# A change to a kernel

A Trainium2 kernel in raw Bass. Each change is traced through the code before it is run; then its result is given, and at the end why.

## The inputs

The reference program's inputs, by name, type and shape:

~~~text
r_bottom_output: float32 [512, 128]
ids: int32 [512, 26]
tbl_0: float32 [125000, 128]
tbl_1: float32 [1000, 128]
tbl_2: float32 [1000, 128]
tbl_3: float32 [1000, 128]
tbl_4: float32 [1250, 128]
tbl_5: float32 [1000, 128]
tbl_6: float32 [12500, 128]
tbl_7: float32 [1000, 128]
tbl_8: float32 [12500, 128]
tbl_9: float32 [1250, 128]
tbl_10: float32 [1250, 128]
tbl_11: float32 [1250, 128]
tbl_12: float32 [12500, 128]
tbl_13: float32 [12500, 128]
tbl_14: float32 [12500, 128]
tbl_15: float32 [12500, 128]
tbl_16: float32 [1000, 128]
tbl_17: float32 [1250, 128]
tbl_18: float32 [1000, 128]
tbl_19: float32 [1000, 128]
tbl_20: float32 [1000, 128]
tbl_21: float32 [12500, 128]
tbl_22: float32 [1000, 128]
tbl_23: float32 [12500, 128]
tbl_24: float32 [1250, 128]
tbl_25: float32 [1250, 128]
W_top1: float32 [479, 512]
b_top1: float32 [512]
W_top2: float32 [512, 256]
b_top2: float32 [256]
W_top3: float32 [256, 1]
~~~

## The kernel

This version passes the check below.

~~~python
import concourse.bass as bass
from concourse import mybir
from contextlib import ExitStack
P = 128
B = 512
T = B // P
D = 128
NF = 27
FP = 32
NJ = 4
Q = P // NJ
HALF = NF // 2 + 1
NBLK = 3
H1, H2 = 512, 256
C1, C2 = H1 // P, H2 // P
ONEHOT = [1, 2, 3, 5, 7, 16, 18, 19, 20, 22, 24]
GATHER = [f for f in range(26) if f not in ONEHOT]
NO = len(ONEHOT)
NG = len(GATHER)
CUT = NBLK * 4
TURN_SLOTS = [*range(1, CUT), *range(HALF, HALF + NG + 1 - CUT)]
HOT_SLOTS = [CUT, CUT + 1, NF - 2, NF - 1, *range(HALF + NG + 1 - CUT, NF - 2)]
SLOTS = [0] + [None] * (NF - 1)
for _n, _s in enumerate(TURN_SLOTS):
    SLOTS[_s] = GATHER[_n] + 1
for _n, _s in enumerate(HOT_SLOTS):
    SLOTS[_s] = ONEHOT[_n] + 1
ROWS = [*range(NF), CUT, CUT + 1, NF - 1, NF - 1, CUT + 1]
PAIR_ROWS = {0: [(CUT, 2, (0, 1)), (NF, 2, (0, 1)), (NF + 4, 1, (1,))], 1: [(NF - 2, 2, (0, 1)), (NF + 2, 2, (1, 1))]}
COPIES = {1: (0, 0), 2: (0, 1), 3: (1, 0), 4: (0, 2), 6: (1, 1)}
OP = 125
ORS = [8] * 10 + [10]
OR = max(ORS)
HALF_OF = [r // 2 for r in ORS]
BEFORE = [sum(ORS[:i]) for i in range(NO + 1)]
NPAIRS = (NO + 1) // 2
TB = 4
_cuts = [0, TB, 2 * TB, CUT - 1, NG - 1, NG]
BATCHES = list(zip(_cuts[:-1], _cuts[1:]))
NBT = len(BATCHES)
PACE = {4 + 3 * n: ("hot", n) for n in range(1, NO + 1)}
PACE.update({39: ("gram", 1), 41: ("gram", 2), 43: ("gram", 3), 45: ("gram", 4), 47: ("l1", 1), 49: ("l1", 2),
             51: ("l2", 1), 53: ("gram", 5), 55: ("l1", 3), 57: ("gram", 6), 58: ("l1", 4)})
NBANK = 2
NTBL = 3
NHOT = 3
HR = 8
NPAIR = 3
WARM = 17
GH = 16
NH = Q // GH
GB = GH // 2
GW = HALF
def steps():
    hot = [("hot", i) for i in range(NO)]
    turn = [[("turn", t, n) for n in range(NBT)] for t in range(T)]
    gram = [[("gram", t, h) for h in range(NH)] for t in range(T)]
    l1 = [[("l1", t, g) for g in range(2)] for t in range(T)]
    l2 = [[("l2", t, m) for m in range(C2)] for t in range(T)]
    merge, l3 = ([(layer, t) for t in range(T)] for layer in ("merge", "l3"))
    early = turn[0] + turn[1]
    out = hot[:3]
    for n, x in enumerate(hot[3:]):
        out += early[n:n + 1] + [x]
    out += early[NO - 3:]
    out += [gram[0][0], turn[2][0], gram[0][1], merge[0], gram[1][0], turn[2][1], turn[2][2], gram[1][1]]
    out += [l1[0][0], turn[2][3], turn[2][4], l1[0][1], merge[1], ("bottom", 1), gram[2][0], *l2[0]]
    out += [l1[1][0], l3[0], turn[3][0], gram[2][1], l1[1][1], merge[2], turn[3][1], ("bottom", 2), *l2[1], turn[3][2]]
    out += [l1[2][0], l3[1], turn[3][3], ("column", 2, 2), turn[3][4], l1[2][1]]
    return out + [*gram[3], merge[3], ("bottom", 3), ("rest", T - 1), *l2[2], ("last", T - 1), l3[2], *l2[3], l3[3]]
STEPS = steps()
L1_ENDS = [("l1", t, 1) for t in range(T - 1)] + [("last", T - 1)]
TURNS = [x for x in STEPS if x[0] == "turn"]
TAKERS = ["dve" if x[1:] == (T - 1, 3) else "act" for x in TURNS]
def column(s, row):
    if row < NF:
        c = s if s < row < s + HALF else s + HALF
        return c if c != row else None
    if row < NF + 3:
        return s if ROWS[row] == NF - 1 else s + HALF
    if s == 0:
        return CUT
    return CUT + 1 if s == 1 and ROWS[row] == NF - 1 else None
def pair_place():
    places = []
    for a in range(4):
        for b in range(NBLK):
            for row in range(FP):
                c = column(4 * b + a, row)
                if c is not None:
                    i, j = sorted((SLOTS[ROWS[row]], SLOTS[c]))
                    places.append((FP * a + row, b, i * NF - i * (i + 1) // 2 + j - i - 1))
    return places
def tower(nc, bottom, ids, ids_t, tbls, hot_tbls, w1p, w1b, w2, small, out):
    fp32, fp32r, bf16, i32 = (mybir.dt.float32, mybir.dt.float32r, mybir.dt.bfloat16, mybir.dt.int32)
    ALU = mybir.AluOpType
    ACT = mybir.ActivationFunctionType
    ctx = ExitStack()
    with ctx:
        def sb(name, shape, dt=fp32):
            return ctx.enter_context(nc.sbuf_tensor(name, shape, dt))
        def ps(name, shape):
            return ctx.enter_context(nc.psum_tensor(name, shape, fp32))
        def sem(name):
            return ctx.enter_context(nc.semaphore(name))
        ident = sb("ident", [P, P])
        ids_sb = sb("ids_sb", [P, T, 26], i32)
        emb = sb("emb", [P, 2, NG, D])
        bot_sb = sb("bot_sb", [P, T, P])
        embT = sb("embT", [P, T, Q, NJ, FP])
        z_sb = sb("z_sb", [P, 2, 2, NBLK + 1, NJ, Q])
        place_i = sb("place_i", [P, NBLK + 1, NJ, Q], i32)
        far = sb("far", [P, NBLK, NJ, Q])
        row_no = sb("row_no", [P, NJ, Q])
        main_row = sb("main_row", [P, 1])
        other = sb("other", [P, NBLK, NJ, Q], i32)
        corner = sb("corner", [P, NJ, Q], i32)
        w1p_sb = sb("w1p_sb", [P, NBLK, H1])
        w1b_sb = sb("w1b_sb", [P, H1])
        w2_sb = sb("w2_sb", [P, C1, H2])
        small_sb = sb("small_sb", [P, C1 + 2 * C2])
        b1_sb = small_sb[:, 0:C1]
        b2_sb = small_sb[:, C1:C1 + C2]
        w3_sb = small_sb[:, C1 + C2:]
        h1_sb = sb("h1_sb", [P, C1, P])
        h2_sb = sb("h2_sb", [P, C2, P])
        y_sb = sb("y_sb", [P, T])
        warm_sb = sb("warm_sb", [P, B], bf16)
        row_i = sb("row_i", [P, 2, OR], i32)
        row_f = sb("row_f", [P, 2, OR])
        tbl_sb = sb("tbl_sb", [P, (NTBL - 1) * HR + OR, D])
        upper_sb = sb("upper_sb", [P, HR + OR, D], fp32r)
        lower_sb = sb("lower_sb", [P, HR + OR, D], fp32r)
        ids_bc = sb("ids_bc", [P, NTBL, 2, B], i32)
        hot = sb("hot", [P, (NHOT - 1) * HR + OR, B], fp32r)
        turn_ps = [ps(f"turn_ps{i}", [P, TB * P]) for i in range(NBANK)]
        gram_ps = [ps(f"gram_ps{h}", [P, 2, B]) for h in range(NH)]
        mlp_ps = ps("mlp_ps", [P, 2, B])
        pair_ps = [*gram_ps, mlp_ps]
        h1_pair = [mlp_ps[:, c // 2, c % 2 * P:(c % 2 + 1) * P] for c in range(C1)]
        h1_last = [mlp_ps[:, 0, 0:P], turn_ps[0][:, 0:P], turn_ps[1][:, 0:P], gram_ps[0][:, 0, 0:P]]
        h2_pair = [mlp_ps[:, 1, m * P:(m + 1) * P] for m in range(C2)]
        h2_last = [mlp_ps[:, m, 0:P] for m in range(C2)]
        y_ps = mlp_ps[:, 1, 3 * P:3 * P + 1]
        y_last = turn_ps[0][:, P:P + 1]
        ids_in = sem("ids_in")
        bottom_in = sem("bottom_in")
        bottom_out = sem("bottom_out")
        w1_in, w2_in, small_in = sem("w1_in"), sem("w2_in"), sem("small_in")
        tbl_in = [sem(f"tbl_in{i}") for i in range(NTBL)]
        first_in = sem("first_in")
        idbc_in = [sem(f"idbc_in{i}") for i in range(NTBL)]
        gathered = [[sem(f"gathered{t}_{n}") for n in range(NBT)] for t in range(T)]
        const_set = sem("const_set")
        ident_zero = sem("ident_zero")
        place_set = sem("place_set")
        row_ready = sem("row_ready")
        less_ready = sem("less_ready")
        upper_ready = sem("upper_ready")
        lower_ready = sem("lower_ready")
        hot_ready = sem("hot_ready")
        warm_ready = sem("warm_ready")
        place_ready = sem("place_ready")
        other_ready = sem("other_ready")
        merged = sem("merged")
        z_rest_ready = sem("z_rest_ready")
        z0_ready = sem("z0_ready")
        turn_done = sem("turn_done")
        hot_done = sem("hot_done")
        hot_out = [sem(f"hot_out{n}") for n in range(NPAIR)]
        turn_out = {"act": sem("turn_out_act"), "dve": sem("turn_out_dve")}
        gram_done = sem("gram_done")
        gram_out = {"act": sem("gram_out_act"), "dve": sem("gram_out_dve")}
        l1_done, l2_done, l3_done = sem("l1_done"), sem("l2_done"), sem("l3_done")
        h1_ready = {"act": sem("h1_act"), "dve": sem("h1_dve")}
        h2_ready = {"act": sem("h2_act"), "dve": sem("h2_dve")}
        y_out = sem("y_out")
        stored = sem("stored")
        block = ctx.enter_context(nc.Block())
        def wait_copied(eng, bank, whole=True):
            n = len(range(bank, NPAIRS, NPAIR))
            eng.wait_ge(hot_out[bank], n + (whole and (NPAIRS - 1) % NPAIR == bank))
        def block_of(i, places, r):
            return (i - NO) % places * HR + r
        def blocks(i, places, r, n):
            first = block_of(i, places, r)
            return slice(first, first + n)
        def wait_turned(eng, u):
            e = TAKERS[u]
            eng.wait_ge(turn_out[e], sum(TAKERS[v] == e for v in range(u + 1)))
        def wait_features(eng, t):
            last = TURNS.index(("turn", t, NBT - 1))
            for e in ("act", "dve"):
                n = sum(TAKERS[v] == e for v in range(last + 1))
                if n:
                    eng.wait_ge(turn_out[e], n)
            if t == 0:
                for bank in range(NPAIR):
                    wait_copied(eng, bank, whole=False)
                eng.wait_ge(bottom_out, 1)
        def take_turn(eng, copy, x):
            u = TURNS.index(x)
            s0, s1 = BATCHES[x[2]]
            eng.wait_ge(turn_done, u + 1)
            src = turn_ps[u % NBANK][:, 0:(s1 - s0) * P].rearrange("p (s j q) -> p j q s", s=s1 - s0, j=NJ)
            first = TURN_SLOTS[s0]
            dst = embT[:, x[1], :, :, first:first + s1 - s0].rearrange("p q j s -> p j q s")
            copy(dst, src).then_inc(turn_out[TAKERS[u]], 1)
        def take_gram(eng, copy, t, h, quadrants, who):
            eng.wait_ge(gram_done, t * NH + h + 1)
            if h == 0 and t >= 2:
                eng.wait_ge(l1_done, 2 * (t - 1))
            for j in quadrants:
                for a in range(4):
                    nb = NBLK + (a < 2)
                    own = gram_ps[h][FP * j:FP * (j + 1), :, j % 2 * 2 * GW + a:]
                    own = bass.AP(own.tensor, own.offset, [own.ap[0], [GW, 2], [4, nb], [B, 2], [4 * GW, GB]])
                    dst = z_sb[FP * a:FP * (a + 1), t % 2, :, 0:nb, j, h * GH:(h + 1) * GH]
                    last = copy(dst.rearrange("p w b (k q) -> p w b k q", k=2), own)
            last.then_inc(gram_out[who], 1)
        def merge(dve, t):
            for e in ("act", "dve"):
                dve.wait_ge(gram_out[e], NH * (t + 1))
            part = z_sb[:, t % 2]
            nc.vector.copy_predicated(part[:, 0, 1:NBLK], other[:, 1:NBLK], part[:, 1, 1:NBLK])\
                .then_inc(z_rest_ready, 1)
            nc.vector.copy_predicated(part[:, 0, 0], other[:, 0], part[:, 1, 0]).then_inc(merged, 1)
            dve.wait_ge(merged, t + 1)
            nc.vector.copy_predicated(part[0:2 * FP, 0, 0], corner[0:2 * FP], part[0:2 * FP, 0, NBLK])\
                .then_inc(z0_ready, 1)
        def place_masks(dve):
            dve.wait_ge(place_set, 1)
            for a in range(4):
                quad = slice(FP * a, FP * (a + 1))
                nc.vector.tensor_scalar(far[quad], place_i[quad, 0:NBLK], float(-FP * a - a - HALF // 2), None,
                                        ALU.add).then_inc(place_ready, 1)
                nc.vector.tensor_scalar(row_no[quad], place_i[quad, 0], float(-FP * a), None, ALU.add)\
                    .then_inc(place_ready, 1)
            dve.wait_ge(place_ready, 8)
            nc.vector.tensor_tensor(far[:], far[:], far[:], ALU.mult).then_inc(place_ready, 1)
            nc.vector.tensor_scalar(main_row[:], row_no[:, 0, 0:1], NF + 1.5, None, ALU.is_lt).then_inc(place_ready, 1)
            nc.vector.tensor_scalar(corner[:], row_no[:], NF + 2.5, None, ALU.is_gt)
            dve.wait_ge(place_ready, 10)
            nc.vector.tensor_scalar(other[:], far[:], float((HALF // 2 - 1) ** 2) + 0.5, main_row[:, 0:1],
                                    ALU.is_gt, ALU.mult).then_inc(other_ready, 1)
            dve.wait_ge(other_ready, 1)
        def relu(eng, who, out, src, bias):
            if who == "act":
                return nc.scalar.activation(out, src, ACT.Relu, bias=bias)
            return nc.vector.tensor_scalar(out, src, bias, 0.0, ALU.add, ALU.max)
        def h1_place(t):
            return h1_pair if t < T - 1 else h1_last
        def y_place(t):
            return y_ps if t < T - 1 else y_last
        def h1_taker(t, c):
            return ("act", "dve")[c // 2 if t < T - 1 else c % 2]
        def layer1_out(eng, who, t):
            if t == 0:
                eng.wait_ge(small_in, 16)
            for c in range(C1):
                if h1_taker(t, c) == who:
                    eng.wait_ge(l1_done, 2 * t + (c // 2 if t < T - 1 else c) + 1)
                    relu(eng, who, h1_sb[:, c, :], h1_place(t)[c], b1_sb[:, c:c + 1]).then_inc(h1_ready[who], 1)
        def layer2_out(eng, who, t):
            place = h2_pair if t < T - 1 else h2_last
            for m in range(C2):
                if who == ("act" if t < T - 1 or m == 0 else "dve"):
                    eng.wait_ge(l2_done, t + 1 if t < T - 1 else t + m + 1)
                    relu(eng, who, h2_sb[:, m, :], place[m], b2_sb[:, m:m + 1]).then_inc(h2_ready[who], 1)
        @block.sync
        def _(sp):
            def load_rows(i, r0, r1, table, landed):
                sp.dma_start(tbl_sb[:, blocks(i, NTBL, r0, r1 - r0), :], table[:, r0:r1, :]).then_inc(landed, 16)
            def load_table(i):
                a = i % NTBL
                if i >= NTBL:
                    sp.wait_ge(lower_ready, 2 * (i - NTBL + 1))
                sp.dma_start(ids_bc[:, a, 0, :], ids_t[i:i + 1, :].to_broadcast([P, B])).then_inc(idbc_in[a], 16)
                table = hot_tbls[:, BEFORE[i]:BEFORE[i + 1], :]
                if i == 0:
                    load_rows(i, 0, HALF_OF[0], table, first_in)
                    load_rows(i, HALF_OF[0], ORS[0], table, tbl_in[a])
                else:
                    load_rows(i, 0, ORS[i], table, tbl_in[a])
            sp.dma_start(ids_sb[:], ids.rearrange("(p t) f -> p t f", p=P)).then_inc(ids_in, 16)
            load_table(0)
            load_table(1)
            for i in range(2, 5):
                load_table(i)
            sp.dma_start(bot_sb[:], bottom.rearrange("d (t n) -> d t n", t=T)).then_inc(bottom_in, 16)
            for i in range(5, NO):
                load_table(i)
            sp.dma_start(w1p_sb[:], w1p).then_inc(w1_in, 16)
            sp.dma_start(w1b_sb[:], w1b).then_inc(w1_in, 16)
            sp.dma_start(w2_sb[:], w2.rearrange("(k p) n -> p k n", p=P)).then_inc(w2_in, 16)
            sp.dma_start(small_sb[:], small).then_inc(small_in, 16)
            sp.wait_ge(y_out, T)
            sp.dma_start(out.rearrange("(p t) o -> p (t o)", t=T), y_sb[:]).then_inc(stored, 16)
            sp.wait_ge(stored, 16)
        @block.gpsimd
        def _(pool):
            pool.memset(ident[:], 0.0).then_inc(ident_zero, 1)
            pool.iota(row_i[:, 0], pattern=[[1, OR]], base=0, channel_multiplier=ORS[0]).then_inc(const_set, 1)
            pool.iota(row_i[:, 1], pattern=[[1, OR]], base=0, channel_multiplier=OR).then_inc(const_set, 1)
            pool.iota(place_i[:], pattern=[[-4, NBLK + 1], [0, NJ], [0, Q]], base=0,
                      channel_multiplier=1).then_inc(place_set, 1)
            pool.wait_ge(ident_zero, 1)
            pool.affine_select(out=ident[:], in_=ident[:], compare_op=ALU.not_equal, fill=1.0, base=0,
                               pattern=[[-1, P]], channel_multiplier=1).then_inc(const_set, 1)
            pool.wait_ge(ids_in, 16)
            for t in range(T):
                for n, (s0, s1) in enumerate(BATCHES):
                    if t >= 2:
                        pool.wait_ge(turn_done, TURNS.index(("turn", t - 2, n)) + 1)
                    for s in range(s0, s1):
                        f = GATHER[s]
                        if t * NG + s in PACE:
                            stage, n_done = PACE[t * NG + s]
                            pool.wait_ge({"hot": hot_done, "gram": gram_done, "l1": l1_done, "l2": l2_done}[stage],
                                         n_done)
                        pool.indirect_dma_start(emb[:, t % 2, s, :], None, tbls[f],
                                                bass.IndirectOffsetOnAxis(ids_sb[:, t, f:f + 1], 0))\
                            .then_inc(gathered[t][n], 16)
        @block.scalar
        def _(act):
            def less_one(i):
                a = i % NTBL
                act.wait_ge(idbc_in[a], 16 * (i // NTBL + 1))
                if i >= NTBL:
                    act.wait_ge(hot_ready, BEFORE[i - NTBL + 1])
                nc.scalar.activation(ids_bc[0:OP, a, 1, :], ids_bc[0:OP, a, 0, :], ACT.Copy, bias=-1.0)\
                    .then_inc(less_ready, 1)
            def upper_part(i, halves=(0, 1)):
                b, a = i % 2, i % NTBL
                if i >= 2:
                    act.wait_ge(hot_done, i - 1)
                    act.wait_ge(lower_ready, 2 * (i - 1))
                n = HALF_OF[i]
                for r in [n * h for h in halves]:
                    if i == 0 and r == 0:
                        act.wait_ge(first_in, 16)
                    else:
                        act.wait_ge(tbl_in[a], 16 * (i // NTBL + 1))
                    nc.scalar.copy(upper_sb[0:OP, blocks(i, 2, r, n)], tbl_sb[0:OP, blocks(i, NTBL, r, n)])\
                        .then_inc(upper_ready, 1)
            def pair_out(k, part):
                act.wait_ge(hot_done, min(2 * k + 2, NO))
                pair = pair_ps[k % NPAIR]
                own = [(HOT_SLOTS[2 * k], 2, (0, 1)) if 2 * k + 1 < NO else (HOT_SLOTS[2 * k], 1, (0,))]
                rows = PAIR_ROWS.get(k, own)
                row, n, of = rows[part]
                for tiles in ([slice(0, T)] if k < NPAIRS - 1 else [slice(0, 1), slice(1, T)]):
                    nt = tiles.stop - tiles.start
                    if n == 1 or of[0] == of[1]:
                        src = pair[:, of[0]:of[0] + 1].to_broadcast([P, n, B]) if n > 1 else pair[:, of[0]:of[0] + 1]
                    else:
                        src = pair[:]
                    last = nc.scalar.copy(
                        embT[:, tiles, :, :, row:row + n].rearrange("p t q j s -> p t j q s"),
                        src[:, :, tiles.start * P:tiles.stop * P].rearrange("p s (t j q) -> p t j q s", t=nt, j=NJ))
                    if part == len(rows) - 1:
                        last.then_inc(hot_out[k % NPAIR], 1)
            upper_part(0, halves=(0,))
            less_one(0)
            upper_part(0, halves=(1,))
            less_one(1)
            for x in STEPS:
                if x[0] == "hot" and x[1] + 1 < NO:
                    upper_part(x[1] + 1)
                if x[0] == "hot":
                    i = x[1]
                    if i + 2 < NO:
                        less_one(i + 2)
                    if i in COPIES:
                        pair_out(*COPIES[i])
                    elif i % 2 == 1 or i == NO - 1:
                        pair_out(i // 2, 0)
                    if i == 8:
                        act.wait_ge(bottom_in, 16)
                        nc.scalar.copy(embT[:, :, :, :, 0].rearrange("p t q j -> p t j q"),
                                       bot_sb[:].rearrange("p t (j q) -> p t j q", j=NJ)).then_inc(bottom_out, 1)
                elif x[0] == "turn" and TAKERS[TURNS.index(x)] == "act":
                    take_turn(act, nc.scalar.copy, x)
                elif x[0] == "gram":
                    take_gram(act, nc.scalar.copy, x[1], x[2], (2, 3), "act")
                elif x in L1_ENDS:
                    layer1_out(act, "act", x[1])
                elif x[0] == "l2" and x[2] == C2 - 1:
                    layer2_out(act, "act", x[1])
                elif x[0] == "l3":
                    t = x[1]
                    act.wait_ge(l3_done, t + 1)
                    nc.scalar.copy(y_sb[:, t:t + 1], y_place(t)).then_inc(y_out, 1)
        @block.vector
        def _(dve):
            nc.vector.memset(warm_sb[:], 0.0).then_inc(warm_ready, 1)
            dve.wait_ge(const_set, 2)
            nc.vector.tensor_copy(row_f[:], row_i[:]).then_inc(row_ready, 1)
            dve.wait_ge(row_ready, 1)
            for i in range(NO):
                b, a = i % 2, i % NTBL
                dve.wait_ge(idbc_in[a], 16 * (i // NTBL + 1))
                if i >= NHOT:
                    dve.wait_ge(hot_done, i - NHOT + 1)
                rows = row_f[:, int(ORS[i] == OR)]
                single = HALF_OF[0] if i == 0 else 0
                for r in range(single):
                    nc.vector.tensor_scalar(hot[0:OP, block_of(i, NHOT, r), :], ids_bc[0:OP, a, 0, :], rows[0:OP, r:r + 1],
                                            None, ALU.is_equal).then_inc(hot_ready, 1)
                dve.wait_ge(less_ready, i + 1)
                for r in range(single, ORS[i], 2):
                    nc.vector.tensor_scalar(hot[0:OP, blocks(i, NHOT, r, 2), :], ids_bc[0:OP, a, :, :],
                                            rows[0:OP, r:r + 1], None, ALU.is_equal).then_inc(hot_ready, 2)
                if i >= 2:
                    dve.wait_ge(hot_done, i - 1)
                dve.wait_ge(upper_ready, 2 * (i + 1))
                step = HALF_OF[i] if i < 2 else ORS[i]
                for r in range(0, ORS[i], step):
                    nc.vector.tensor_tensor(lower_sb[0:OP, blocks(i, 2, r, step)],
                                            tbl_sb[0:OP, blocks(i, NTBL, r, step)],
                                            upper_sb[0:OP, blocks(i, 2, r, step)].bitcast(fp32),
                                            ALU.subtract).then_inc(lower_ready, step // HALF_OF[i])
            place_masks(dve)
            for x in STEPS:
                if x[0] == "turn" and TAKERS[TURNS.index(x)] == "dve":
                    take_turn(dve, nc.vector.tensor_copy, x)
                elif x[0] == "gram":
                    t = x[1]
                    h = x[2]
                    take_gram(dve, nc.vector.tensor_copy, t, h, (0, 1), "dve")
                elif x[0] == "merge":
                    merge(dve, x[1])
                elif x in L1_ENDS:
                    layer1_out(dve, "dve", x[1])
                elif x[0] == "l2" and x[2] == C2 - 1:
                    layer2_out(dve, "dve", x[1])
        @block.tensor
        def _(pe):
            pe.wait_ge(warm_ready, 1)
            for _ in range(WARM):
                nc.tensor.matmul(turn_ps[0][:], warm_sb[:, 0:P], warm_sb[:], start=True, stop=True)
            def hot_table(i):
                b, bank = i % 2, pair_ps[i // 2 % NPAIR][:, i % 2]
                if i // 2 >= NPAIR:
                    pe.wait_ge(hot_out[i // 2 % NPAIR], i // 2 // NPAIR)
                n = HALF_OF[i]
                for r in range(ORS[i]):
                    if r % n == 0:
                        pe.wait_ge(upper_ready, 2 * i + r // n + 1)
                    pe.wait_ge(hot_ready, BEFORE[i] + r + 1)
                    nc.tensor.matmul(bank, upper_sb[0:OP, block_of(i, 2, r), :], hot[0:OP, block_of(i, NHOT, r), :],
                                     start=(r == 0), stop=False)
                for r in range(ORS[i]):
                    if r % n == 0:
                        pe.wait_ge(lower_ready, 2 * i + r // n + 1)
                    last = nc.tensor.matmul(bank, lower_sb[0:OP, block_of(i, 2, r), :], hot[0:OP, block_of(i, NHOT, r), :],
                                            start=False, stop=(r == ORS[i] - 1))
                last.then_inc(hot_done, 1)
            def transposes(t, n):
                s0, s1 = BATCHES[n]
                u = TURNS.index(("turn", t, n))
                if n == 0 and t == 0:
                    pe.wait_ge(const_set, 3)
                pe.wait_ge(gathered[t][n], 16 * (s1 - s0))
                if u >= NBANK:
                    wait_turned(pe, u - NBANK)
                for s in range(s0, s1):
                    last = nc.tensor.transpose(turn_ps[u % NBANK][:, (s - s0) * P:(s - s0 + 1) * P],
                                               emb[:, t % 2, s, :], ident[:])
                last.then_inc(turn_done, 1)
            def gram(t, h):
                if h == 0:
                    wait_features(pe, t)
                if t == 0 and h == 1:
                    wait_copied(pe, 1)
                if t == 1 and h == 0:
                    wait_copied(pe, (NPAIRS - 1) % NPAIR)
                if t > 0:
                    for who in ("act", "dve"):
                        pe.wait_ge(gram_out[who], (t - 1) * NH + h + 1)
                for q in range(GH):
                    for j in range(0, NJ, 2):
                        own = embT[:, t, h * GH + q, j:j + 2, :]
                        windows = bass.AP(own.tensor, own.offset, [own.ap[0], [FP, 2], [HALF, 2], [1, GW]])
                        out = gram_ps[h][FP * j:FP * (j + 2), q // GB, q % GB * 4 * GW:(q % GB + 1) * 4 * GW]
                        last = nc.tensor.matmul(out, own.rearrange("p j s -> p (j s)"), windows,
                                                start=True, stop=True)
                last.then_inc(gram_done, 1)
            def bottom(t, c):
                nc.tensor.matmul(h1_place(t)[c], w1b_sb[:, c * P:(c + 1) * P], bot_sb[:, t],
                                 start=True, stop=False)
            def first_bottom(t):
                if t == 0:
                    pe.wait_ge(w1_in, 32)
                    wait_copied(pe, 2)
                else:
                    pe.wait_ge(h1_ready["act"], 2 * t)
                bottom(t, 0)
            def layer1_column(t, c):
                if t > 0 and c == 2:
                    pe.wait_ge(y_out, t)
                if c > 0:
                    bottom(t, c)
                else:
                    pe.wait_ge(z_rest_ready, t + 1)
                    pe.wait_ge(z0_ready, t + 1)
                for b in (*range(1, NBLK), 0):
                    last = nc.tensor.matmul(h1_place(t)[c], w1p_sb[:, b, c * P:(c + 1) * P],
                                            z_sb[:, t % 2, 0, b, :, :].rearrange("p j q -> p (j q)"),
                                            start=False, stop=(b == 0))
                return last
            def layer1(t, g):
                if t == 0 and g == 0:
                    first_bottom(t)
                for c in (2 * g, 2 * g + 1):
                    if ("column", t, c) not in STEPS:
                        last = layer1_column(t, c)
                last.then_inc(l1_done, 1)
            def other_bottoms(t):
                for u in range(len(TURNS) - NBANK, len(TURNS)):
                    wait_turned(pe, u)
                for c in range(1, C1):
                    if c == C1 - 1:
                        for who in ("act", "dve"):
                            pe.wait_ge(gram_out[who], t * NH + 1)
                    bottom(t, c)
            def layer1_last(t):
                pe.wait_ge(z_rest_ready, T)
                for blocks in ((1, 2), (0,)):
                    if blocks == (0,):
                        pe.wait_ge(z0_ready, T)
                    for c in range(C1):
                        for b in blocks:
                            last = nc.tensor.matmul(h1_place(t)[c], w1p_sb[:, b, c * P:(c + 1) * P],
                                                    z_sb[:, t % 2, 0, b, :, :].rearrange("p j q -> p (j q)"),
                                                    start=False, stop=(b == 0))
                        if blocks == (0,):
                            last.then_inc(l1_done, 1)
            def layer2(t, m):
                if t == 0 and m == 0:
                    pe.wait_ge(w2_in, 16)
                place = h2_pair if t < T - 1 else h2_last
                if t < T - 1 and m == 0:
                    pe.wait_ge(h1_ready["dve"], 2 * t + 2)
                if t == T - 1 and m == 1:
                    pe.wait_ge(y_out, t)
                for c in range(C1):
                    if m == 0:
                        n = c % 2 if t < T - 1 else c // 2
                        pe.wait_ge(h1_ready[h1_taker(t, c)], 2 * t + n + 1)
                    last = nc.tensor.matmul(place[m], w2_sb[:, c, m * P:(m + 1) * P], h1_sb[:, c, :],
                                            start=(c == 0), stop=(c == C1 - 1))
                if t == T - 1 or m == C2 - 1:
                    last.then_inc(l2_done, 1)
            def layer3(t):
                if t < T - 1:
                    pe.wait_ge(h2_ready["act"], C2 * (t + 1))
                for m in range(C2):
                    if t == T - 1:
                        pe.wait_ge(h2_ready[("act", "dve")[m]], (C2 * t + 1, 1)[m])
                    last = nc.tensor.matmul(y_place(t), h2_sb[:, m, :], w3_sb[:, m:m + 1],
                                            start=(m == 0), stop=(m == C2 - 1))
                last.then_inc(l3_done, 1)
            for x in STEPS:
                if x[0] == "hot":
                    hot_table(x[1])
                elif x[0] == "turn":
                    transposes(x[1], x[2])
                elif x[0] == "gram":
                    gram(x[1], x[2])
                elif x[0] == "column":
                    layer1_column(x[1], x[2])
                elif x[0] == "l1":
                    layer1(x[1], x[2])
                elif x[0] == "bottom":
                    first_bottom(x[1])
                elif x[0] == "rest":
                    other_bottoms(x[1])
                elif x[0] == "last":
                    layer1_last(x[1])
                elif x[0] == "l2":
                    layer2(x[1], x[2])
                elif x[0] == "l3":
                    layer3(x[1])
def kernel(**inputs):
    import numpy as _np
    import concourse.bacc as _bacc
    from concourse import mybir as _mybir
    from concourse.bass_utils import run_bass_kernel_spmd as _run
    nc = _bacc.Bacc("TRN2", target_bir_lowering=False, num_devices=1)
    pairs = NF * (NF - 1) // 2
    w1 = _np.asarray(inputs["W_top1"])
    ids = _np.asarray(inputs["ids"])
    w1_pairs = _np.zeros((P, NBLK, H1), w1.dtype)
    for part, block, row in pair_place():
        w1_pairs[part, block] = w1[row]
    hot_tables = _np.zeros((P, BEFORE[NO], D), _np.asarray(inputs["tbl_1"]).dtype)
    for i, f in enumerate(ONEHOT):
        hot_tables[:OP, BEFORE[i]:BEFORE[i + 1]] = _np.asarray(inputs[f"tbl_{f}"]).reshape(OP, ORS[i], D)
    laid = {
        "bottom_t": _np.asarray(inputs["r_bottom_output"]).reshape(P, T, D).transpose(2, 1, 0).reshape(D, B),
        "ids": ids,
        "ids_t": ids[:, ONEHOT].T.reshape(NO, P, T).transpose(0, 2, 1).reshape(NO, B),
        **{f"tbl_{f}": inputs[f"tbl_{f}"] for f in GATHER},
        "hot_tables": hot_tables,
        "w1_pairs": w1_pairs,
        "w1_bottom": w1[pairs:],
        "W_top2": inputs["W_top2"],
        "small": _np.concatenate([_np.asarray(inputs[n]).reshape(-1, P).T for n in ("b_top1", "b_top2", "W_top3")], 1),
    }
    arrays, aps = {}, {}
    for name, a in laid.items():
        a = _np.ascontiguousarray(a)
        arrays[f"in_{name}_dram"] = a
        aps[name] = nc.dram_tensor(f"in_{name}_dram", a.shape, _mybir.dt.from_np(a.dtype),
                                   kind="ExternalInput").ap()
    out = nc.dram_tensor("out_0_dram", (B, 1), _mybir.dt.float32, kind="ExternalOutput").ap()
    tower(nc, aps["bottom_t"], aps["ids"], aps["ids_t"], {f: aps[f"tbl_{f}"] for f in GATHER}, aps["hot_tables"],
          aps["w1_pairs"], aps["w1_bottom"], aps["W_top2"], aps["small"], out)
    r = _run(nc, [arrays], core_ids=[0])
    return r.results[0]["out_0_dram"]
~~~

## The check

Each version is built for the chip and then run in the instruction-level simulator with its race detector on. The run must end, and the outputs must be finite and agree with the reference within bounds. A version can fail by a data race, a semaphore race, a deadlock, NaN or inf, wrong values, a read of memory that it has not written, or a refusal by the build. The simulator fills memory that was never written with NaN and refuses most reads of bytes that still belong to an earlier tile.

## Change 1, to the kernel above

~~~diff
--- before.py
+++ after.py
@@ -46,7 +46,7 @@
 NHOT = 3
 HR = 8
 NPAIR = 3
-WARM = 17
+WARM = (5, 5)
 GH = 16
 NH = Q // GH
 GB = GH // 2
@@ -133,6 +133,9 @@
         lower_sb = sb("lower_sb", [P, HR + OR, D], fp32r)
         ids_bc = sb("ids_bc", [P, NTBL, 2, B], i32)
         hot = sb("hot", [P, (NHOT - 1) * HR + OR, B], fp32r)
+        ids_row = z_sb[0:1].rearrange("p s w b j q -> p (s w b j q)")[:, 0:B].bitcast(i32)
+        ids_row_r = hot[0:1, NHOT * HR, :]
+        one_r = sb("one_r", [1, 1], fp32r)
         turn_ps = [ps(f"turn_ps{i}", [P, TB * P]) for i in range(NBANK)]
         gram_ps = [ps(f"gram_ps{h}", [P, 2, B]) for h in range(NH)]
         mlp_ps = ps("mlp_ps", [P, 2, B])
@@ -141,6 +144,7 @@
         h1_last = [mlp_ps[:, 0, 0:P], turn_ps[0][:, 0:P], turn_ps[1][:, 0:P], gram_ps[0][:, 0, 0:P]]
         h2_pair = [mlp_ps[:, 1, m * P:(m + 1) * P] for m in range(C2)]
         h2_last = [mlp_ps[:, m, 0:P] for m in range(C2)]
+        first_ids = mlp_ps[:, 0]
         y_ps = mlp_ps[:, 1, 3 * P:3 * P + 1]
         y_last = turn_ps[0][:, P:P + 1]
         ids_in = sem("ids_in")
@@ -149,6 +153,8 @@
         w1_in, w2_in, small_in = sem("w1_in"), sem("w2_in"), sem("small_in")
         tbl_in = [sem(f"tbl_in{i}") for i in range(NTBL)]
         first_in = sem("first_in")
+        row_in, row_cast = sem("row_in"), sem("row_cast")
+        spread, first_id = sem("spread"), sem("first_id")
         idbc_in = [sem(f"idbc_in{i}") for i in range(NTBL)]
         gathered = [[sem(f"gathered{t}_{n}") for n in range(NBT)] for t in range(T)]
         const_set = sem("const_set")
@@ -275,7 +281,10 @@
                 a = i % NTBL
                 if i >= NTBL:
                     sp.wait_ge(lower_ready, 2 * (i - NTBL + 1))
-                sp.dma_start(ids_bc[:, a, 0, :], ids_t[i:i + 1, :].to_broadcast([P, B])).then_inc(idbc_in[a], 16)
+                if i == 0:
+                    sp.dma_start(ids_row, ids_t[0:1, :]).then_inc(row_in, 16)
+                else:
+                    sp.dma_start(ids_bc[:, a, 0, :], ids_t[i:i + 1, :].to_broadcast([P, B])).then_inc(idbc_in[a], 16)
                 table = hot_tbls[:, BEFORE[i]:BEFORE[i + 1], :]
                 if i == 0:
                     load_rows(i, 0, HALF_OF[0], table, first_in)
@@ -325,10 +334,12 @@
         def _(act):
             def less_one(i):
                 a = i % NTBL
-                act.wait_ge(idbc_in[a], 16 * (i // NTBL + 1))
+                if i > 0:
+                    act.wait_ge(idbc_in[a], 16 * (i // NTBL + (a > 0)))
                 if i >= NTBL:
                     act.wait_ge(hot_ready, BEFORE[i - NTBL + 1])
-                nc.scalar.activation(ids_bc[0:OP, a, 1, :], ids_bc[0:OP, a, 0, :], ACT.Copy, bias=-1.0)\
+                src = ids_bc[0:OP, a, 0, :] if i > 0 else first_ids[0:OP]
+                nc.scalar.activation(ids_bc[0:OP, a, 1, :], src, ACT.Copy, bias=-1.0)\
                     .then_inc(less_ready, 1)
             def upper_part(i, halves=(0, 1)):
                 b, a = i % 2, i % NTBL
@@ -360,6 +371,8 @@
                         src[:, :, tiles.start * P:tiles.stop * P].rearrange("p s (t j q) -> p t j q s", t=nt, j=NJ))
                     if part == len(rows) - 1:
                         last.then_inc(hot_out[k % NPAIR], 1)
+            act.wait_ge(spread, 1)
+            nc.scalar.copy(ids_bc[0:OP, 0, 0, :], first_ids[0:OP]).then_inc(first_id, 1)
             upper_part(0, halves=(0,))
             less_one(0)
             upper_part(0, halves=(1,))
@@ -396,16 +409,26 @@
             nc.vector.memset(warm_sb[:], 0.0).then_inc(warm_ready, 1)
             dve.wait_ge(const_set, 2)
             nc.vector.tensor_copy(row_f[:], row_i[:]).then_inc(row_ready, 1)
+            dve.wait_ge(warm_ready, 1)
+            nc.vector.tensor_scalar(one_r[:], warm_sb[0:1, 0:1], 1.0, None, ALU.add).then_inc(row_cast, 1)
+            dve.wait_ge(row_in, 16)
+            nc.vector.tensor_copy(ids_row_r, ids_row).then_inc(row_cast, 1)
             dve.wait_ge(row_ready, 1)
             for i in range(NO):
                 b, a = i % 2, i % NTBL
-                dve.wait_ge(idbc_in[a], 16 * (i // NTBL + 1))
+                if i == 0:
+                    dve.wait_ge(spread, 1)
+                else:
+                    dve.wait_ge(idbc_in[a], 16 * (i // NTBL + (a > 0)))
                 if i >= NHOT:
                     dve.wait_ge(hot_done, i - NHOT + 1)
                 rows = row_f[:, int(ORS[i] == OR)]
                 single = HALF_OF[0] if i == 0 else 0
                 for r in range(single):
-                    nc.vector.tensor_scalar(hot[0:OP, block_of(i, NHOT, r), :], ids_bc[0:OP, a, 0, :], rows[0:OP, r:r + 1],
+                    if r == 2:
+                        dve.wait_ge(first_id, 1)
+                    own = first_ids[0:OP] if r < 2 else ids_bc[0:OP, a, 0, :]
+                    nc.vector.tensor_scalar(hot[0:OP, block_of(i, NHOT, r), :], own, rows[0:OP, r:r + 1],
                                             None, ALU.is_equal).then_inc(hot_ready, 1)
                 dve.wait_ge(less_ready, i + 1)
                 for r in range(single, ORS[i], 2):
@@ -437,8 +460,14 @@
         @block.tensor
         def _(pe):
             pe.wait_ge(warm_ready, 1)
-            for _ in range(WARM):
-                nc.tensor.matmul(turn_ps[0][:], warm_sb[:, 0:P], warm_sb[:], start=True, stop=True)
+            def warm(n):
+                for _ in range(n):
+                    nc.tensor.matmul(turn_ps[0][:], warm_sb[:, 0:P], warm_sb[:], start=True, stop=True)
+            warm(WARM[0])
+            pe.wait_ge(row_cast, 2)
+            nc.tensor.matmul(first_ids, one_r[:].to_broadcast([1, P]), ids_row_r, start=True, stop=True)\
+                .then_inc(spread, 1)
+            warm(WARM[1])
             def hot_table(i):
                 b, bank = i % 2, pair_ps[i // 2 % NPAIR][:, i % 2]
                 if i // 2 >= NPAIR:
~~~

### Trace

1. Hunks in order.
- `WARM` becomes the tuple `(5, 5)`.
- New views: `ids_row` (first 512 words of `z_sb`, partition 0, int32) and `ids_row_r` (`hot[0:1, 24, :]`). New tensor: `one_r` [1,1] fp32r.
- New view `first_ids = mlp_ps[:, 0]`, which is one whole PSUM bank.
- New semaphores `row_in`, `row_cast`, `spread`, `first_id`.
- sync: table 0's ids go as one row to `ids_row`. `idbc_in[0]` loses one increment of 16.
- scalar: `less_one` has new counts and, for i=0, the source `first_ids`. A new copy writes `first_ids` to `ids_bc[0:125, 0, 0]`.
- vector: it makes `one_r`, casts the row, waits `spread`, and for r=0,1 compares against `first_ids`.
- tensor: 5 warm matmuls, a K=1 matmul into `first_ids`, then 5 more.

2. Space. `one_r` is 4 bytes. Sum per partition:
- ident 512, ids_sb 416, emb 15360, bot_sb 2048, embT 65536, z_sb 8192: 92064.
- place_i 2048, far 1536, row_no 512, main_row 4, other 1536, corner 512: 98212.
- w1p 6144, w1b 2048, w2 4096, small 32, h1 2048, h2 1024, y 16, warm 1024: 114644.
- row_i and row_f 160, tbl 13312, upper and lower 18432, ids_bc 12288, hot 53248: 212084.
With `one_r` this is 212088, against about 208 KiB. Rounding the small tensors to 32 bytes adds about 100. It fits. PSUM stays at 2+4+2 = 8 banks.

3. Does anything write the aliases too early? `z_sb` is first written by `take_gram`, after `gram_done`. That follows the PE's `wait_ge(row_cast, 2)`, which follows the cast's read of `ids_row`. Block 24 of `hot` is written again only at i=10: (10-11)%3*8 = 16, giving blocks 16 to 25. DVE passes `wait_ge(spread, 1)` before any table, so the PE read of the row is over. Both aliases are ordered.

4. First writes. SP fills `ids_row`, and DVE waits `row_in` 16 before the cast. `one_r` = 0 + 1.0 comes from `warm_sb` after `warm_ready` 1, so the same-engine read has its semaphore. `row_cast` gains 1 at `one_r` and 1 at the cast, and the PE waits for 2, the total. Nothing unwritten is read.

5. Is the matmul legal and exact? The stationary operand is [1,128] by a zero-step broadcast, the moving one [1,512] and the output [128,512] fp32 in one bank. Both operands are fp32r, each written by DVE as fp32r. The ids of table 0 lie below 125*8 = 1000, which is 10 bits. The values 1.0 and id should survive the fp32r rounding, so the product equals the id. The ACT copy to int32 is exact, and -1 is formed from the same fp32 values. No wrong number comes from here.

6. Counts for `idbc_in[0]`. i=3 waits 16*(1+0) = 16 and its DMA is the first on that semaphore. i=6 waits 32, i=9 waits 48. For a=1, i=1 waits 16 and i=4 waits 32; for a=2, i=2 waits 16. All match. The i=0 wait is replaced by `spread`, plus `first_id` at r=2.

7. `ids_bc` slot 0. The ACT copy writes it and increments `first_id`; DVE waits at r=2 of `single` = 4. The pairs r=4 and 6 need `less_ready` 1 as well. SP overwrites the slot for i=3 after `lower_ready` 2, which DVE gives after all its reads of table 0. This is ordered, and the ACT write is ordered through `first_id`.

8. Does a cycle exist? PE waits for DVE's casts, which wait for Pool's two iotas and SP's row. ACT and DVE then wait for `spread`. SP's first three tables wait for nothing. No cycle.

9. Is `mlp_ps[:, 0]` reused too early? The next writer is `hot_table(4)`: pair 4//2%3 = 2, bank 0. It waits `upper_ready` 9, after `less_one(0)` in ACT's stream with `less_ready` already met by DVE, and `hot_ready` 33, after the r=0,1 compares. The write is ordered after all readers.

10. Who reads `first_ids`, and when? ACT: `act.wait_ge(spread, 1)` and `nc.scalar.copy(ids_bc[0:OP, 0, 0, :], first_ids[0:OP])`. DVE: `dve.wait_ge(spread, 1)` and then, for r=0, `own = first_ids[0:OP]`. Both start on the same increment. Both read partitions 0 to 124, columns 0 to 511, of the same bank. Does a semaphore stand between them? `first_id` is waited only at r=2, after both PSUM compares have been issued. Nothing holds the ACT copy until they end. The two streams overlap from their start in all four quadrants. `less_one(0)` is a further ACT read with no wait on DVE's r=0,1.

11. Is read against read harmless? As data it is: no byte changes. The Trainium skill's PSUM page says otherwise for the bank: ScalarE and VectorE reading one bank and quadrant together raise `PSUM_COLLISION`, with both reads returning mostly wrong data, even on the same bytes. The rest of the kernel keeps such pairs apart: `take_gram` gives ACT quadrants 2,3 and DVE 0,1; `h1_taker` splits by bank; `h2_last` uses two banks.

12. Does another access share the bank at that time? The second `warm` writes `turn_ps[0]`, and tables 0 to 3 write the gram banks. No PE write meets the bank.

13. Weighing. Counts, aliases, space and values hold. The one fault is the pair of unordered reads of one PSUM bank by ACT and DVE right after `spread`, met on every schedule. If the check counts only pairs with a write, the version passes; if it applies the bank rule as the skill states it, it fails there first. The forecast leans slightly to a bank conflict.

Verdict before the run: it fails with a data race (chance of passing: 46 in 100).

### Result

The version failed with a data race.

~~~text
PsumBankConflict: PSUM bank conflict (core 0): Activation READ(mlp_ps) and the earlier DVE READ(mlp_ps) both use PSUM bank 6, partitions 0-31, and nothing orders them: the earlier instruction is DVE instruction #6 and engine Activation is only synchronized with DVE instructions through #4.
Prior Instruction I-594 : DVE TensorScalarPtr out=[dt.float32r@hot_set+4608:[[13312, 125], [1, 512]]] in=[dt.float32@mlp_ps_set:[[1024, 125], [1, 512]], dt.float32@row_f_set+1:[[20, 125], [1, 1]]] op0=AluOpType.is_equal reverse0=False op1=AluOpType.bypass reverse1=False apply_transpose=False is_tensor_scalar_addr=False is_scalar_tensor_tensor=False is_tensor_tensor_scan=False negate_second_output=False  update:S[hot_ready]++1
Current Instruction I-318 : ACT TensorCopy wait:S[spread]>=1 out=[dt.int32@ids_bc_set:[[3072, 125], [1, 512]]] in=[dt.float32@mlp_ps_set:[[1024, 125], [1, 512]]]  update:S[first_id]++1
~~~

## Trying a fix

Steps 10 and 11 found it. I-318 is ACT's copy into `ids_bc`, I-594 one of DVE's r < 2 compares, both reading `mlp_ps` bank 6. `less_one(0)` carries the same slip. DVE must read the SBUF copy after `first_id`, leaving ACT the bank's only reader.

~~~diff
--- before.py
+++ after.py
@@ -418,5 +418,5 @@
                 b, a = i % 2, i % NTBL
                 if i == 0:
-                    dve.wait_ge(spread, 1)
+                    dve.wait_ge(first_id, 1)
                 else:
                     dve.wait_ge(idbc_in[a], 16 * (i // NTBL + (a > 0)))
@@ -426,8 +426,5 @@
                 single = HALF_OF[0] if i == 0 else 0
                 for r in range(single):
-                    if r == 2:
-                        dve.wait_ge(first_id, 1)
-                    own = first_ids[0:OP] if r < 2 else ids_bc[0:OP, a, 0, :]
-                    nc.vector.tensor_scalar(hot[0:OP, block_of(i, NHOT, r), :], own, rows[0:OP, r:r + 1],
+                    nc.vector.tensor_scalar(hot[0:OP, block_of(i, NHOT, r), :], ids_bc[0:OP, a, 0, :], rows[0:OP, r:r + 1],
                                             None, ALU.is_equal).then_inc(hot_ready, 1)
                 dve.wait_ge(less_ready, i + 1)
~~~

DVE no longer reads `first_ids`; both ACT reads of it are in one queue. `first_id` follows `spread`, so DVE stays ordered behind the PE matmul. `hot_table(4)` reuses the bank only after `hot_ready` 33, which follows DVE's waits on `first_id` and `less_ready`. No count or space total changes, and no cycle forms, since ACT's copy needs only `spread`. The remaining risk is a fault that the first one hid, such as rounding in the fp32r product. Chance of passing: 90 in 100.

The patched version passed the check.

The pass confirms that the unordered reads of `mlp_ps` bank 6 by ACT and DVE, `less_one(0)`'s included, were the failing fault and that no other fault lay behind them in this check; the patched version was not run on a chip. The patch cures the fault: ACT alone reads the bank. It gives up the overlap of DVE's first two compares with ACT's copy, and DVE's direct PSUM reads. Making ACT wait for `hot_ready` 2 before its copy would keep those reads; no run tested that.

## Why change 1 failed

The deciding rule is on the Trainium skill's PSUM page: two engines may not use one bank × quadrant together, reads included. Before the change, a DMA put table 0's ids in `ids_bc`, so both engines read them from SBUF, where no bank rule applies.

A chip would be harmed where the reads overlap: the page measured `PSUM_COLLISION` (status 1004) and mostly wrong data for ScalarE-read with VectorE-read. This kernel on a chip: not run.

The trace in hindsight. Steps 10 and 11 decided it, and both hold. The recount agrees with the rest: 212084 bytes plus 4, `idbc_in[0]` waits of 16, 32 and 48, `upper_ready` 9 and `hot_ready` 33 for table 4, and block 24 written again only by table 10. The result settles step 13's open doubt: the checker counts two engines' unordered reads of one bank and quadrant as a conflict. The patched version leaves the row aliases, the K=1 fp32r product and the `idbc_in` counts as they were, and its pass supports the steps on them. It leaves `less_one(0)` reading `first_ids`, which is safe because no DVE instruction reads that bank any longer at that point.

To carry over. When a change lets ScalarE and VectorE both read PSUM, on one semaphore or on two, check that their PSUM operands lie in different banks or quadrants, or that one read waits for the other, although neither writes.
